# Two graph convolutions, then an edge-attention graph layer with residual outputs

A Trainium2 kernel in raw Bass, and a series of changes to it. Each change is traced through the code, then its result is given.

The 100000 edges form 782 tiles of 128, taken in 98 groups of at most eight, and three passes run over the groups. In each pass the gpsimd engine gathers source rows by indirect DMA into `ring`, which has 21 group slots. The vector engine builds a weighted one-hot `S` per tile in four buffers, and the tensor engine's `sum_group` accumulates rows times `S` into 512-column PSUM banks. The scalar engine evacuates each closed bank; in the first two passes `layer` multiplies it by the layer weight and the vector and scalar engines finish it, while the third pass uses softmax weights that are computed chunk by chunk. Semaphores such as `landed`, `S_built`, `summed`, `evacd` and `l_free` carry the order between engines, and a flag selects a slower fallback after the main path.

## The inputs

The reference program's inputs, by name, type and shape:

~~~text
x: float32 [6250, 128]
src: int32 [100000]
dst: int32 [100000]
edge_attr_128: float32 [100000, 128]
edge_weight: float32 [100000]
L0_gnn_W1: float32 [128, 128]
L0_gnn_b1: float32 [128]
L0_gnn_W2: float32 [128, 128]
L0_gnn_b2: float32 [128]
L1_gnn_fc_w: float32 [128, 128]
L1_gnn_fc_r_w: float32 [128, 128]
L1_gnn_attn_w: float32 [1, 384]
L1_gnn_loop_w: float32 [128, 128]
~~~

## The kernel

This version passes the check below. Parts that the changes do not touch are left out, as marked.

~~~python
import concourse.bass as bass
from concourse import mybir
from contextlib import ExitStack
FP32 = mybir.dt.float32
BF16 = mybir.dt.bfloat16
I32 = mybir.dt.int32
ALU = mybir.AluOpType
ACT = mybir.ActivationFunctionType
AX = mybir.AxisListType
N, E, D = 6250, 100000, 128
P = 128
W = 128
GT = 8
T = -(-E // P)
G = -(-T // GT)
TC = G * GT
EB = -(-T // P)
FT = E // P
FR = E - FT * P
NB = -(-N // P)
NP = NB * P
NLAST = N - (NB - 1) * P
XW = D + 4
BW = 512
NK = -(-NP // BW)
MARGIN = (W - GT) // 2
R = 21
R0 = 20
NS = 4
NR = 4
ND = 16
NJ = 6
CH = [4] * 23 + [2, 2, 2]
HALO = 3 * P
DOFF = 2 * P
DLEN = DOFF + TC * P + 2 * P
FAR = float(1 << 20)
BIG = 1.0e30
EPS = 1.0e-5
SLOPE = 0.01
assert sum(CH) == G and TC - T < GT
def base(t):
    return min(max(GT * t - MARGIN, 0), NP - W)
def tiles(q):
    return range(q * GT, min((q + 1) * GT, T))
def pieces(t):
    b, out = base(t), []
    for k in range(b // BW, (b + W - 1) // BW + 1):
        lo, hi = max(b, k * BW), min(b + W, (k + 1) * BW)
        out.append((k, lo - k * BW, hi - k * BW, lo - b))
    return out
def blocks(k):
    return range(k * BW // P, min((k + 1) * BW // P, NB))
FIRST = [min(t for t in range(T) if any(p[0] == k for p in pieces(t))) for k in range(NK)]
LAST = [max(t for t in range(T) if any(p[0] == k for p in pieces(t))) for k in range(NK)]
CLOSE = [t // GT for t in LAST]
TURN = [q - 3 for q in CLOSE]
CHUNK = [sum(CH[:c]) for c in range(len(CH) + 1)]
LANES = 3
def chunk_of(q):
    return next(c for c in range(len(CH)) if q < CHUNK[c + 1])
def turned_with(q):
    c = chunk_of(q)
    return c + 1 if q + 1 == CHUNK[c + 1] and c + 1 < len(CH) else c
def build(nc, x, src, dst, edge_attr, edge_weight, W1, b1, W2, b2, fc_w, fc_r_w, attn_w, loop_w, out):
    ctx = ExitStack()
    with ctx:
        def sb(name, shape, dt=FP32):
            return ctx.enter_context(nc.sbuf_tensor(name, shape, dt))
        def sem(name):
            return ctx.enter_context(nc.semaphore(name))
        def scratch(name, shape, dt=FP32):
            return nc.dram_tensor(name, shape, dt).ap()
# ... lines 74 to 91 left out
        SR = sb("SR", [P, NS + NR, GT, W])
        S, rh = SR[:, 0:NS], SR[:, NS:NS + NR]
        SH = SR[:, :, :, :].rearrange("p s t w -> p (s t w)").bitcast(BF16).rearrange("p (s t w) -> p s t w", s=ND, t=GT)
        srcC = sb("srcC", [P, TC], I32)
        rankC = sb("rankC", [P, TC])
        ewC = sb("ewC", [P, TC])
# ... lines 98 to 103 left out
        U = sb("U", [P, 4700])
# ... lines 105 to 161 left out
        baseWi, baseW = U[:, 0:TC].bitcast(I32), U[:, TC:2 * TC]
        dcol, wcol, Wm = U[:, 1600:1600 + GT], U[:, 1608:1608 + GT], U[:, 1616:1617]
        stageW = U[:, 1624:1624 + GT].bitcast(I32)
        wred, wdiag, wden = U[:, 1664:1664 + P], U[:, 1792:1792 + 2 * P], U[:, 2048:2048 + NB]
        wtmp = U[:, 2112:2112 + 3 * NB].rearrange("p (k b) -> p k b", k=3)
        wx, wpre, wout, wxT = U[:, 2304:2304 + XW], Lb[:, 0, 0:D], Lb[:, 1, 0:D], Lb[:, 2, 0:D]
        ps = [ctx.enter_context(nc.psum_tensor(f"ps{k}", [P, BW], FP32)) for k in range(8)]
        sems = {}
        def s(name):
            if name not in sems:
                sems[name] = sem(name)
            return sems[name]
        landed = [sem(f"landed{j}") for j in range(LANES)]
        rh_loaded = [sem(f"rh_loaded{j}") for j in range(NR)]
        xres_loaded = [sem(f"xres_loaded{j}") for j in range(2)]
        lo_loaded = [sem(f"lo_loaded{j}") for j in range(2)]
        drows_loaded = [sem(f"drows_loaded{j}") for j in range(2)]
        block = ctx.enter_context(nc.Block())
        def await_rows(eng, p, ts):
            for i in [p * T + t for t in ts][-LANES:]:
                eng.wait_ge(landed[i % LANES], 16 * (i // LANES + 1))
        def rh_turns(d):
            return 16 * (d // NR + 1) + 16 * sum(1 for e in range(d + 1) if e % G == G - 1 and e % NR == d % NR)
        def closed(p, k):
            return p * G + CLOSE[k] + 1
        def any_wide(eng):
            eng.wait_ge(s("flag_made"), 1)
            return eng.If(eng.value_load(flag[0:1, 0:1], min_val=0, max_val=1) != 0)
        def ecols(g):
            return bass.ds(g * GT, GT)
        @block.sync
        def _(sp):
            sp.wait_ge(s("pads_set"), 4)
            def load_rows(dram, tile, loaded, first):
                for b in range(first, EB - 1):
                    sp.dma_start(tile[:, b, :], dram[b * P * P:(b + 1) * P * P].rearrange("(t p) -> t p", p=P)).then_inc(loaded, 16)
                last = FT - (EB - 1) * P
                sp.dma_start(tile[0:last, EB - 1, :], dram[(EB - 1) * P * P:FT * P].rearrange("(t p) -> t p", p=P)).then_inc(loaded, 16)
                sp.dma_start(tile[last:last + 1, EB - 1, 0:FR], dram[FT * P:E].rearrange("(a n) -> a n", a=1)).then_inc(loaded, 16)
# ... lines 201 to 218 left out
            def load_rh(q, slot):
                n = min(GT, FT - q * GT)
                if n < GT:
                    sp.dma_start(rh[0:FR, slot, n, :], edge_attr[FT * P:E, :]).then_inc(rh_loaded[slot], 16)
                sp.dma_start(rh[:, slot, 0:n, :], edge_attr[q * GT * P:(q * GT + n) * P, :].rearrange("(t p) d -> p t d", p=P)
                             ).then_inc(rh_loaded[slot], 16)
            def load_lo(q):
                sp.dma_start(loB[:, q % 2, :], lo_d[q * GT * P:(q + 1) * GT * P].rearrange("(a n) -> a n", a=1).broadcast_to([P, GT * P])
                             ).then_inc(lo_loaded[q % 2], 16)
# ... lines 228 to 243 left out
            def load_xres(k):
                if k >= 2:
                    sp.wait_ge(s("residual_added"), k - 1)
                b0, b1_ = blocks(k)[0], blocks(k)[-1] + 1
                if b1_ * P <= N:
                    sp.dma_start(xres[:, k % 2, 0:b1_ - b0, :], x[b0 * P:b1_ * P, :].rearrange("(b p) d -> p b d", p=P)).then_inc(xres_loaded[k % 2], 16)
                else:
                    sp.dma_start(xres[0:NLAST, k % 2, 0, :], x[b0 * P:N, :]).then_inc(xres_loaded[k % 2], 16)
# ... lines 252 to 259 left out
            def load_drows(c):
                t0, n = CHUNK[c] * GT, min(CHUNK[c + 1] * GT, T) - CHUNK[c] * GT
                first = DOFF + (t0 - 1) * P - 1
                sp.dma_start(dR[0:n, c % 2, :], bass.AP(dpad_d.tensor, first, [[P, n], [1, 386]])).then_inc(drows_loaded[c % 2], 16)
            sp.wait_ge(s("picked"), T)
            sp.wait_ge(s("rh_dotted"), G)
# ... lines 266 to 278 left out
            with any_wide(sp):
# ... lines 280 to 292 left out
                with sp.Fori(0, G - 1) as g:
                    sp.wait_ge(s("wide_group"), g + (4 * G + 1))
                    sp.sem_inc(s("sp_passed"))
                    sp.dma_start(rh[:, 0], edge_attr[bass.ds(g * (GT * P), GT * P), :].rearrange("(t p) d -> p t d", p=P)).then_inc(s("wide_rh"), 16)
                sp.wait_ge(s("wide_group"), 5 * G)
                n = FT - (G - 1) * GT
# ... lines 299 to 305 left out
                    sp.wait_ge(s("wide_out"), b + 1)
                    sp.dma_start(out[b * P:min(N, (b + 1) * P), :], wout[0:min(P, N - b * P), :]).then_inc(s("wide_stored"), 16)
                sp.wait_ge(s("wide_stored"), 16 * NB)
        @block.gpsimd
        def _(pool):
            nc.gpsimd.memset(srcR[:, EB - 1, :], 0).then_inc(s("pads_set"), 1)
            nc.gpsimd.memset(dstR[:, EB - 1, :], int(FAR)).then_inc(s("pads_set"), 1)
            nc.gpsimd.memset(ewR[:, EB - 1, :], 0.0).then_inc(s("pads_set"), 1)
            nc.gpsimd.iota(iota_i[:, :], [[1, P]], base=0, channel_multiplier=0).then_inc(s("iota_made"), 1)
            nc.gpsimd.iota(pidx_i[:, :], [[1, 1]], base=0, channel_multiplier=1).then_inc(s("iota_made"), 1)
            nc.gpsimd.memset(rows[:, NB - 1, 0:D], 0.0).then_inc(s("pads_set"), 1)
            nc.gpsimd.iota(baseI, [[GT, TC]], base=-MARGIN, channel_multiplier=0).then_inc(s("iota_made"), 1)
            def gathers(p, table, width):
                for q in range(G):
                    gg = p * G + q
                    if p == 0 and q == R0:
                        pool.wait_ge(s("x1_stored"), 16 * 7)
                    if p == 0 and q == R - 9:
                        pool.wait_ge(s("setup_done"), 1)
                        pool.wait_ge(s("dpad_stored"), 48)
                    if gg >= R:
                        pool.wait_ge(s("summed"), gg - R + 1)
                    for k, t in enumerate(tiles(q)):
                        i = p * T + t
                        if i >= LANES:
                            pool.wait_ge(landed[i % LANES], 16 * (i // LANES))
                        pool.indirect_dma_start(ring[:, gg % R, k, 0:width], None, (x if p == 0 and q < R0 else table)[:, :],
                                                bass.IndirectOffsetOnAxis(ap=srcC[:, t:t + 1], axis=0)).then_inc(landed[i % LANES], 16)
                    if p == 0 and q == P // GT - 1:
                        pool.wait_ge(s("cols_copied"), 7)
            pool.wait_ge(s("cols_copied"), 1)
            gathers(0, x1_d, D)
            pool.wait_ge(s("h1_stored"), 16 * NK)
            gathers(1, h1_d, D)
            pool.wait_ge(s("x2_stored"), 16 * NK)
            gathers(2, x2_d, XW)
            def wide_gathers(n, phase, table, width, stored):
                pool.wait_ge(stored, 16)
                with pool.Fori(0, G) as g:
                    pool.wait_ge(s("wide_group"), g + (phase * G + 1))
                    pool.sem_inc(s("pool_passed"))
                    nc.gpsimd.tensor_copy(stageW, srcC[:, ecols(g)]).then_inc(s("wide_staged"), 1)
                    pool.wait_ge(s("wide_staged"), g + (n * G + 1))
                    pool.sem_inc(s("pool_passed"))
                    for k in range(GT):
                        pool.indirect_dma_start(wring[:, k, 0:width], None, table[:, :],
                                                bass.IndirectOffsetOnAxis(ap=stageW[:, k:k + 1], axis=0)).then_inc(s("wide_gathered"), 16)
            with any_wide(pool):
                pool.wait_ge(s("out_stored"), 16 * NK)
                nc.gpsimd.iota(baseWi, [[GT, TC]], base=-MARGIN, channel_multiplier=0).then_inc(s("wide_iota"), 1)
                wide_gathers(0, 1, x1_d, D, s("wide_x1_stored"))
# ... lines 357 to 360 left out
        def _(pe):
            pe.wait_ge(s("ident_made"), 1)
            turns = [0]
            def rows_to_cols(tile, first, n):
                i = turns[0]
                turns[0] += 1
                if i >= 4:
                    pe.wait_ge(s("cols_copied"), i - 3)
                for b in range(n):
                    last = nc.tensor.transpose(ps[i % 4][:, b * P:(b + 1) * P], tile[:, first + b, :], ident[:, :])
                last.then_inc(s("cols_ready"), 1)
            pe.wait_ge(s("srcF_made"), 1)
# ... lines 373 to 392 left out
            def clear(bank, m):
                nc.tensor.matmul(bank, zero_h[0:1, 0:m], zero_h[0:1, :], start=True, stop=False)
            def deg_cols(k):
                pe.wait_ge(s("deg_evac"), k + 1)
                for j, b in enumerate(blocks(k)):
                    last = nc.tensor.matmul(ps[5][:, b:b + 1], deg3[:, k % 2, j * P:(j + 1) * P], ones[0:3, 0:1], start=True, stop=True)
                last.then_inc(s("deg_cols"), 1)
            for q in range(G):
                pe.wait_ge(s("deg_onehot"), q + 1)
                for j, t in enumerate(tiles(q)):
                    for k, lo, hi, w0 in pieces(t):
                        if t == FIRST[k]:
# ... lines 405 to 410 left out
                for k in range(NK):
                    if CLOSE[k] == q - 1:
                        deg_cols(k)
            deg_cols(NK - 1)
            def lookup(q):
                pe.wait_ge(s("lo_onehot"), q + 1)
                if q >= 2:
                    pe.wait_ge(s("prod_made"), q - 1)
                for j in range(GT):
                    for part in range(3):
                        last = nc.tensor.matmul(ps[3 + q % 2][:, 64 * j:64 * j + NB], ohL[:, q % 2, j * P:(j + 1) * P], tab[:, part, :],
                                                start=part == 0, stop=part == 2)
                last.then_inc(s("looked_up"), 1)
            def open_bank(p, k):
                if p * NK + k >= 2:
                    pe.wait_ge(s("evacd"), p * NK + k - 1)
                acc = ps[(p * NK + k) % 2]
                clear(acc[:, :], P)
                if p == 2:
                    clear(ps[2 + k % 2][:, :], P)
                    return
                if p == 1:
                    pe.wait_ge(s("h1_made"), k + 1)
                for j, b in enumerate(blocks(k)):
                    nc.tensor.matmul(acc[:, j * P:(j + 1) * P], rows[:, b, 0:D], ident[:, :], start=False, stop=False)
            def sum_group(p, q):
                gg = p * G + q
                await_rows(pe, p, tiles(q))
                if p == 2:
                    pe.wait_ge(rh_loaded[(G + q) % NR], rh_turns(G + q))
                pe.wait_ge(s("S_built"), gg + 1)
                for j, t in enumerate(tiles(q)):
                    for k, lo, hi, w0 in pieces(t):
                        if t == FIRST[k]:
                            open_bank(p, k)
                        last = nc.tensor.matmul(ps[(p * NK + k) % 2][:, lo:hi], ring[:, gg % R, j, 0:D], S[:, gg % NS, j, w0:w0 + hi - lo],
                                                start=False, stop=t == LAST[k])
                        if p == 2:
                            last = nc.tensor.matmul(ps[2 + k % 2][:, lo:hi], rh[:, (G + q) % NR, j, :], S[:, gg % NS, j, w0:w0 + hi - lo],
                                                    start=False, stop=t == LAST[k])
                last.then_inc(s("summed"), 1)
            def layer(p, k, weight):
                gb = p * NK + k
                pe.wait_ge(s("evacd"), gb + 1)
                if gb:
                    pe.wait_ge(s("l_free"), gb)
                for j, b in enumerate(blocks(k)):
                    last = nc.tensor.matmul(ps[2][:, j * P:(j + 1) * P], aggT[:, gb % 2, j * P:(j + 1) * P], weight[:, :], start=True, stop=True)
                last.then_inc(s("l_prod"), 1)
            def s1_rows(k):
                pe.wait_ge(s("diag_made"), k + 1)
                if k:
                    pe.wait_ge(s("s1B_made"), k)
                for j, b in enumerate(blocks(k)):
                    last = nc.tensor.matmul(ps[3][:, j * P:(j + 1) * P], ones[:, :], diag[:, j, :], start=True, stop=True)
                last.then_inc(s("s1_spread"), 1)
            pe.wait_ge(s("tab_split"), 1)
            pe.wait_ge(s("x1_made"), 7)
            pe.wait_ge(s("x1_made_act"), 7)
            lookup(0)
            for q in range(G):
                if q + 1 < R0:
                    lookup(q + 1)
                sum_group(0, q)
                for k in range(NK):
                    if CLOSE[k] == q - 1:
                        layer(0, k, w1)
                if q == R0 + 4:
                    pe.wait_ge(s("odd_found"), 1)
                    nc.tensor.transpose(ps[4][0:1, 0:P], odd[:, 3:4], ident[:, :]).then_inc(s("odd_turned"), 1)
            layer(0, NK - 1, w1)
            for q in range(G):
                sum_group(1, q)
                for k in range(NK):
                    if CLOSE[k] == q - 1:
                        layer(1, k, w2)
                    if CLOSE[k] == q - 3:
                        s1_rows(k)
            layer(1, NK - 1, w2)
            for k in range(NK):
                if CLOSE[k] > G - 4:
                    s1_rows(k)
            def turn_e(c):
                t0, n = CHUNK[c] * GT, min(CHUNK[c + 1] * GT, T) - CHUNK[c] * GT
                pe.wait_ge(s("e_made"), c + 1)
                if c:
                    pe.wait_ge(s("shifted"), c)
                for h in range(3):
                    last = nc.tensor.transpose(ps[4][0:n, h * P:(h + 1) * P], eC[:, t0 + h:t0 + h + n], ident[:, :])
                last.then_inc(s("e_turned"), 1)
            def turn_alpha(c):
                t0, n = CHUNK[c] * GT, min(CHUNK[c + 1] * GT, T) - CHUNK[c] * GT
                pe.wait_ge(s("alpha_rows"), c + 1)
                nc.tensor.transpose(ps[5][:, 0:n], alR[0:n, :], ident[0:n, 0:n]).then_inc(s("alpha_turned"), 1)
            def turn_x(k):
                if k:
                    pe.wait_ge(s("xT_evac"), k)
                for j, b in enumerate(blocks(k)):
                    last = nc.tensor.transpose(ps[7][:, j * P:(j + 1) * P], rows[:, b, 0:D], ident[:, :])
                last.then_inc(s("xT_made"), 1)
            def fin(k):
                return ps[6][:, 0:len(blocks(k)) * P] if k + 1 < NK else ps[7][:, 2 * P:3 * P]
            def begin_out(k):
                pe.wait_ge(s("xT_evac"), k + 1)
                if 0 < k < NK - 1:
                    pe.wait_ge(s("fin_free"), k)
                xT = x2T if k + 1 < NK else tail[:, 0]
                nc.tensor.matmul(fin(k), zero_h[0:1, 0:P], zero_h[0:1, 0:len(blocks(k)) * P], start=True, stop=False)
                for j, b in enumerate(blocks(k)):
                    blk = slice(j * P, (j + 1) * P)
                    nc.tensor.matmul(fin(k)[:, blk], xT[:, blk], wz[:, :], start=False, stop=False)
# ... lines 522 to 557 left out
            def wide_node_sum(at):
                for k in range(GT):
                    last = nc.tensor.matmul(ps[2][:, at:at + 1], S[:, 0, k, :], ones[:, 0:1], start=k == 0, stop=k == GT - 1)
                return last
            def wide_row_sum(a, tile):
                for k in range(GT):
                    last = nc.tensor.matmul(ps[2][:, a * W:(a + 1) * W], tile[:, k, 0:D], S[:, 0, k, :], start=k == 0, stop=k == GT - 1)
                return last
            def wide_agg():
                wide_row_sum(0, wring)
                wide_row_sum(1, rh[:, 0])
                wide_node_sum(2 * W).then_inc(s("wide_summed"), 1)
            def wide_layer(l, weight):
                for b in range(NB):
                    blk = slice(b * P, (b + 1) * P)
                    pe.wait_ge(s("wide_u"), l * NB + b + 1)
                    nc.tensor.transpose(ps[0][:, 0:P], rows[:, b, 0:D], ident[:, :]).then_inc(s("wide_turned"), 1)
                    pe.wait_ge(s("wide_self"), l * NB + b + 1)
                    nc.tensor.matmul(ps[1][:, 0:D], wideA[:, blk], weight[:, :], start=True, stop=True).then_inc(s("wide_prod"), 1)
# ... lines 577 to 599 left out
        def _(act):
            for k in range(NK):
                act.wait_ge(s("deg_summed"), CLOSE[k] + 1)
                if k >= 2:
                    act.wait_ge(s("deg_cols"), k - 1)
# ... lines 605 to 613 left out
            def evacuate(p, k):
# ... lines 615 to 617 left out
                if p == 2:
                    if 0 < k < NK - 1:
                        act.wait_ge(s("fin_prod"), k)
                    ax, ar = (aggx, aggr) if k + 1 < NK else (tail[:, 1], tail[:, 2])
                    nc.scalar.copy(ax[:, 0:n], ps[gb % 2][:, 0:n])
                    nc.scalar.copy(ar[:, 0:n], ps[2 + k % 2][:, 0:n]).then_inc(s("evacd"), 1)
                    return
                if gb >= 2:
                    act.wait_ge(s("l_prod"), gb - 1)
                nc.scalar.copy(aggT[:, gb % 2, 0:n], ps[gb % 2][:, 0:n]).then_inc(s("evacd"), 1)
            act.wait_ge(s("x1_stored"), 16 * 7)
            for k in range(NK):
# ... lines 630 to 636 left out
                act.dma_start(h1_d[b0 * P:b1_ * P, :].rearrange("(b p) d -> p b d", p=P), rows[:, b0:b1_, 0:D]).then_inc(s("h1_stored"), 16)
            def spread_s1(k):
                n = len(blocks(k))
                act.wait_ge(s("s1_spread"), k + 1)
                if k >= 2:
                    act.wait_ge(s("picked"), sum(1 for t in range(T) if (base(t) + W - 1) // BW < k - 1))
                if k:
                    act.wait_ge(s("s1B_made"), k)
                    nc.scalar.copy(s1B[:, k % 2, 0:P], s1B[:, 1 - k % 2, BW:BW + P])
                nc.scalar.copy(s1B[:, k % 2, P:P + n * P], ps[3][:, 0:n * P]).then_inc(s("s1B_made"), 1)
            for k in range(NK):
                evacuate(1, k)
                n = len(blocks(k))
                act.wait_ge(s("l_free"), NK + k + 1)
                nc.scalar.activation(pre[:, k % 2, 0:n, :], pre[:, k % 2, 0:n, :], ACT.Sigmoid).then_inc(s("sigm"), 1)
                act.wait_ge(s("stats_made"), k + 1)
                nc.scalar.activation(sd[:, 0:n], mv[:, 0:n, 1], ACT.Sqrt, bias=epsc[:, 0:1]).then_inc(s("std_made"), 1)
                if k:
                    spread_s1(k - 1)
            spread_s1(NK - 1)
            def copy_x(k):
                n = len(blocks(k))
                act.wait_ge(s("xT_made"), k + 1)
                if 0 < k < NK - 1:
                    act.wait_ge(s("fin_prod"), k)
                if k + 1 < NK:
                    nc.scalar.copy(x2T[:, 0:n * P], ps[7][:, 0:n * P]).then_inc(s("xT_evac"), 1)
                else:
                    nc.scalar.copy(tail[:, 0], ps[7][:, 0:P]).then_inc(s("xT_evac"), 1)
            def at(k):
                return slice(0, len(blocks(k))) if k + 1 < NK else slice(4, 5)
            def root(k):
                act.wait_ge(s("stats_made"), NK + k + 1)
                nc.scalar.activation(sd[:, at(k)], mv[:, at(k), 1], ACT.Sqrt, bias=epsc[:, 0:1]).then_inc(s("std_made"), 1)
            def store(k):
                n = len(blocks(k))
                act.wait_ge(s("out_made"), k + 1)
                b0, b1_ = blocks(k)[0], blocks(k)[-1] + 1
                if b1_ * P <= N:
                    o = outT[:, 0:n * P].rearrange("p (b d) -> p b d", d=D)
                    act.dma_start(out[b0 * P:b1_ * P, :].rearrange("(b p) d -> p b d", p=P), o).then_inc(s("out_stored"), 16)
                else:
                    act.dma_start(out[b0 * P:N, :], tail[0:NLAST, 3]).then_inc(s("out_stored"), 16)
            def exponent(c):
                n = min(CHUNK[c + 1] * GT, T) - CHUNK[c] * GT
                act.wait_ge(s("shifted"), c + 1)
                nc.scalar.activation(ex[0:n, :], ex[0:n, :], ACT.Exp).then_inc(s("e_exp"), 1)
            for c in range(len(CH)):
                exponent(c)
                for k in range(NK - 2):
                    if chunk_of(CLOSE[k] + 6) == c:
                        root(k)
                        store(k)
                if c + 1 == len(CH):
                    nc.scalar.activation(sd[:, 4:5], epsc[:, 0:1], ACT.Sqrt)
                for q in range(G):
# ... lines 693 to 721 left out
        def _(dve):
            v = nc.vector
            steps = [0]
            def link(ins):
                steps[0] += 1
                ins.then_inc(s("dve_step"), 1)
                dve.wait_ge(s("dve_step"), steps[0])
# ... lines 729 to 731 left out
            link(v.tensor_copy(iota[:, :], iota_i[:, :]))
            v.tensor_scalar(ident[:, :], iota[:, :], pidx[:, 0:1], None, ALU.is_equal).then_inc(s("ident_made"), 1)
            dve.wait_ge(s("src0_loaded"), 16)
            v.tensor_copy(srcF[:, 0, :], srcR[:, 0, :]).then_inc(s("srcF_made"), 1)
            link(v.tensor_copy(baseT, baseI))
            link(v.tensor_scalar(baseT, baseT, 0.0, float(NP - W), ALU.max, ALU.min))
            ncol = [0]
            def cols_from(first, n):
                ncol[0] += 1
                dve.wait_ge(s("cols_ready"), ncol[0])
                return slice(first * P, min((first + n) * P, TC)), ps[(ncol[0] - 1) % 4][:, 0:min(n * P, TC - first * P)]
            at, got = cols_from(0, 1)
            v.tensor_copy(srcC[:, at], got).then_inc(s("cols_copied"), 1)
            dve.wait_ge(s("dst_loaded"), 16 * (EB + 1))
            v.tensor_copy(dstF, dstR).then_inc(s("dstF_made"), 1)
# ... lines 747 to 760 left out
            for first, n in ((1, 4), (5, EB - 5)):
                at, got = cols_from(first, n)
                v.tensor_copy(srcC[:, at], got).then_inc(s("cols_copied"), 1)
            v.memset(zero_h[:, :], 0.0)
            v.memset(ones[:, :], 1.0)
# ... lines 766 to 800 left out
            def set_flag():
                dve.wait_ge(s("odd_turned"), 1)
                link(v.tensor_reduce(odd[0:1, 0:1], ps[4][0:1, 0:P], AX.X, ALU.max))
                v.tensor_copy(flag[:, :], odd[0:1, 0:1]).then_inc(s("flag_made"), 1)
# ... lines 805 to 815 left out
            link(v.tensor_scalar(dinv[:, :], ps[5][:, 0:NB], 1.0, None, ALU.add))
            v.tensor_scalar(dtmp[:, 0, :], dinv[:, :], 1e-30, None, ALU.max).then_inc(s("deg_clamped"), 1)
            link(v.tensor_scalar(dtmp[:, 1, :], dinv[:, :], 0.0, None, ALU.is_gt))
            dve.wait_ge(s("deg_root"), 1)
# ... lines 820 to 832 left out
            def build_S(p, q, w):
                gg = p * G + q
                if gg >= NS:
                    dve.wait_ge(s("summed"), gg - NS + 1)
                for j, t in enumerate(tiles(q)):
                    last = v.tensor_scalar(S[:, gg % NS, j, :], iota[:, :], rankC[:, t:t + 1], w[:, t:t + 1], ALU.is_equal, ALU.mult)
                last.then_inc(s("S_built"), 1)
            def lo_onehot(q):
                dve.wait_ge(lo_loaded[q % 2], 16 * (q // 2 + 1))
                if q >= 2:
                    dve.wait_ge(s("looked_up"), q - 1)
                v.tensor_scalar(ohL[:, q % 2, :], loB[:, q % 2, :], pidx[:, 0:1], None, ALU.is_equal).then_inc(s("lo_onehot"), 1)
            def select(q):
                at = slice(q * GT, (q + 1) * GT)
# ... lines 847 to 855 left out
            def rh_dot(d):
                dve.wait_ge(rh_loaded[d % NR], rh_turns(d))
                for j, t in enumerate(tiles(d)):
                    last = v.scalar_tensor_tensor(rh[:, d % NR, j, :], rh[:, d % NR, j, :], 1.0, v2B[:, :], ALU.mult, ALU.mult,
                                                  accum_out=s2C[:, t:t + 1])
                last.then_inc(s("rh_dotted"), 1)
# ... lines 862 to 871 left out
            for q in range(G):
# ... lines 873 to 879 left out
                for k in range(NK):
                    if CLOSE[k] == q - 2:
                        hidden(k)
                q0 = R0 + 8
# ... lines 884 to 886 left out
            for k in range(NK):
                if CLOSE[k] > G - 3:
                    hidden(k)
            def hidden2(k):
                dve.wait_ge(s("l_prod"), NK + k + 1)
                for j, b in enumerate(blocks(k)):
                    last = v.scalar_tensor_tensor(pre[:, k % 2, j, :], ps[2][:, j * P:(j + 1) * P], dinv[:, b:b + 1], b2B[:, :], ALU.mult, ALU.add)
                last.then_inc(s("l_free"), 1)
                n = len(blocks(k))
                dve.wait_ge(s("sigm"), k + 1)
                dve.wait_ge(xres_loaded[k % 2], 16 * (k // 2 + 1))
                v.tensor_tensor(pre[:, k % 2, 0:n, :], pre[:, k % 2, 0:n, :], xres[:, k % 2, 0:n, :], ALU.add).then_inc(s("residual_added"), 1)
                dve.wait_ge(s("residual_added"), k + 1)
                for j in range(n):
                    last = v.bn_stats(bst[:, j, :], pre[:, k % 2, j, :])
                link(last)
                for j in range(n):
                    last = v.bn_aggr(mv[:, j, :], bst[:, j, :])
                last.then_inc(s("stats_made"), 1)
            def normal(k):
                n = len(blocks(k))
                dve.wait_ge(s("std_made"), k + 1)
                link(v.reciprocal(rs[:, 0:n], sd[:, 0:n]))
                for j, b in enumerate(blocks(k)):
                    last = v.tensor_scalar(rows[:, b, 0:D], pre[:, k % 2, j, :], mv[:, j, 0:1], rs[:, j:j + 1], ALU.subtract, ALU.mult)
                link(last)
                for j, b in enumerate(blocks(k)):
                    last = v.scalar_tensor_tensor(pre[:, k % 2, j, :], rows[:, b, 0:D], 1.0, v0B[:, :], ALU.mult, ALU.mult,
                                                  accum_out=rows[:, b, D:D + 1])
                last.then_inc(s("x2_made"), 1)
                if k:
                    dve.wait_ge(s("s1_spread"), k)
                for j, b in enumerate(blocks(k)):
                    last = v.scalar_tensor_tensor(diag[:, j, :], rows[:, b, 0:D], 1.0, v1B[:, :], ALU.mult, ALU.mult, accum_out=s1n[:, b:b + 1])
                link(last)
                for j, b in enumerate(blocks(k)):
                    last = v.tensor_scalar(diag[:, j, :], ident[:, :], s1n[:, b:b + 1], None, ALU.mult)
                last.then_inc(s("diag_made"), 1)
            def pick(t):
                k = (base(t) + W - 1) // BW
                at = P + base(t) - k * BW
                dve.wait_ge(s("s1B_made"), k + 1)
                if t >= NJ:
                    dve.wait_ge(s("picked"), t - NJ + 1)
                v.scalar_tensor_tensor(junk[:, t % NJ, :], iota[:, :], rankC[:, t:t + 1], s1B[:, k % 2, at:at + W], ALU.is_equal, ALU.mult,
                                       accum_out=s1C[:, t:t + 1]).then_inc(s("picked"), 1)
            dve.wait_ge(s("h1_stored"), 16 * NK)
            done = 0
            for q in range(G):
                build_S(1, q, ewC)
                for k in range(NK):
                    if CLOSE[k] == q - 2:
                        hidden2(k)
                    if CLOSE[k] == q - 3:
                        normal(k)
                end = sum(1 for t in range(T) for k in ((base(t) + W - 1) // BW,) if k + 1 < NK and CLOSE[k + 1] <= q - 5)
                for t in range(done, min(end, done + 10)):
                    pick(t)
                done = max(done, min(end, done + 10))
            for k in range(NK):
                if CLOSE[k] > G - 3:
                    hidden2(k)
                if CLOSE[k] > G - 4:
                    normal(k)
            for t in range(done, T):
                pick(t)
            dve.wait_ge(s("picked"), T)
            v.memset(eC[:, 0:1], 0.0)
            v.memset(eC[:, T + 1:TC + 2], 0.0)
            link(v.tensor_tensor(s1C[:, 0:T], s1C[:, 0:T], s2C[:, 0:T], ALU.add))
            lanes2 = ring[:, :, :, :].rearrange("p s t d -> p (s t) d")
            def scores(c):
                a, b = CHUNK[c] * GT + (c > 0), min(CHUNK[c + 1] * GT + 1, T)
                await_rows(dve, 2, range(a, b))
                at = a
                while at < b:
                    place = (2 * G + at // GT) % R * GT + at % GT
                    n = min(b - at, R * GT - place)
                    last = v.tensor_tensor(eC[:, 1 + at:1 + at + n], lanes2[:, place:place + n, D], s1C[:, at:at + n], ALU.add)
                    at += n
                link(last)
                v.scalar_tensor_tensor(eC[:, 1 + a:1 + b], eC[:, 1 + a:1 + b], SLOPE, eC[:, 1 + a:1 + b], ALU.mult, ALU.max
                                       ).then_inc(s("e_made"), 1)
            def segments(c):
                n = min(CHUNK[c + 1] * GT, T) - CHUNK[c] * GT
                dve.wait_ge(drows_loaded[c % 2], 16 * (c // 2 + 1))
                v.tensor_tensor(same[0:n, :], dR[0:n, c % 2, 1:386], dR[0:n, c % 2, 0:385], ALU.is_equal).then_inc(s("penned"), 1)
                dve.wait_ge(s("penned"), c + 1)
                link(v.tensor_scalar(pen[0:n, :], same[0:n, :], -1.0, BIG, ALU.add, ALU.mult))
            def maxima(c):
                n = min(CHUNK[c + 1] * GT, T) - CHUNK[c] * GT
                e = ps[4][0:n, 0:HALO]
                dve.wait_ge(s("e_turned"), c + 1)
                link(v.tensor_tensor_scan(mx[0:n, :], pen[0:n, 0:HALO], e, -BIG, ALU.add, ALU.max))
                link(v.tensor_tensor_scan(mxr[0:n, ::-1], pen[0:n, 1:HALO + 1][:, ::-1], mx[0:n, ::-1], -BIG, ALU.add, ALU.max))
                v.tensor_tensor(ex[0:n, :], e, mxr[0:n, :], ALU.subtract).then_inc(s("shifted"), 1)
            def alphas(c):
                n = min(CHUNK[c + 1] * GT, T) - CHUNK[c] * GT
                dve.wait_ge(s("e_exp"), c + 1)
                link(v.tensor_tensor_scan(den[0:n, :], same[0:n, 0:HALO], ex[0:n, :], 0.0, ALU.mult, ALU.add))
                link(v.tensor_tensor_scan(denr[0:n, ::-1], pen[0:n, 1:HALO + 1][:, ::-1], den[0:n, ::-1], -BIG, ALU.add, ALU.max))
                link(v.reciprocal(denr[0:n, P:2 * P], denr[0:n, P:2 * P]))
                v.tensor_tensor(alR[0:n, :], ex[0:n, P:2 * P], denr[0:n, P:2 * P], ALU.mult).then_inc(s("alpha_rows"), 1)
            def alpha_cols(c):
                t0, n = CHUNK[c] * GT, min(CHUNK[c + 1] * GT, T) - CHUNK[c] * GT
                dve.wait_ge(s("alpha_turned"), c + 1)
                link(v.tensor_copy(alC[:, t0:t0 + n], ps[5][:, 0:n]))
            def at(k):
                return slice(0, len(blocks(k))) if k + 1 < NK else slice(4, 5)
            def summed_up(k):
                n = len(blocks(k))
                return (pre2[:, 0:n * P] if k + 1 < NK else tail[:, 4]).rearrange("p (b d) -> p b d", d=D)
# ... lines 999 to 1042 left out
            def across(col):
                return col.unsqueeze(2).broadcast_to([P, GT, W])
            def wide_group(g, phase):
                dve.wait_ge(s("wide_added"), g * NB + (phase * G * NB + 1))
                dve.sem_inc(s("dve_passed"))
                v.tensor_copy(dcol, dstC[:, ecols(g)]).then_inc(s("wide_group"), 1)
                dve.wait_ge(s("wide_group"), g + (phase * G + 1))
                dve.sem_inc(s("dve_passed"))
            def wide_sums(ph, phase, add):
                with dve.Fori(0, G) as g:
# ... lines 1053 to 1056 left out
                    with dve.Fori(0, NB) as r:
# ... lines 1058 to 1062 left out
                        add(r)
                        v.tensor_scalar(dcol, dcol, float(P), None, ALU.subtract).then_inc(s("wide_added"), 1)
                        dve.wait_ge(s("wide_added"), g * NB + r + (phase * G * NB + 2))
                        dve.sem_inc(s("dve_passed"))
            def wide_add(target, got):
                return v.tensor_tensor(target, target, got, ALU.add)
# ... lines 1069 to 1082 left out
            def wide_stats(n):
                link(v.bn_stats(bst[:, 0, :], wpre))
                v.bn_aggr(mv[:, 0, :], bst[:, 0, :]).then_inc(s("wide_stats"), 1)
                dve.wait_ge(s("wide_std"), n + 2)
                link(v.reciprocal(rs[:, 0:1], sd[:, 0:1]))
            def wide_normal(b, res, ready, dest):
                dve.wait_ge(ready, b + 1)
                dve.wait_ge(s("wide_xr"), 16 * (b + 1))
                v.tensor_tensor(wpre, wpre, res, ALU.add).then_inc(s("wide_res"), 1)
                dve.wait_ge(s("wide_res"), b + 1)
                wide_stats(b)
                link(v.tensor_scalar(dest, wpre, mv[:, 0, 0:1], rs[:, 0:1], ALU.subtract, ALU.mult))
            with any_wide(dve):
# ... lines 1096 to 1104 left out
                link(v.tensor_scalar(dinv[:, :], dinv[:, :], 1.0, None, ALU.add))
                v.tensor_scalar(wtmp[:, 0, :], dinv[:, :], 1e-30, None, ALU.max).then_inc(s("wide_clamped"), 1)
                link(v.tensor_scalar(wtmp[:, 1, :], dinv[:, :], 0.0, None, ALU.is_gt))
                dve.wait_ge(s("wide_std"), 1)
# ... lines 1109 to 1125 left out
                with dve.Fori(0, G) as g:
# ... lines 1127 to 1133 left out
                    with dve.Fori(0, NB) as r:
# ... lines 1135 to 1143 left out
                        v.tensor_tensor(wideA[:, bass.ds(r * P, P)], wideA[:, bass.ds(r * P, P)], wred, ALU.max)
                        v.tensor_scalar(dcol, dcol, float(P), None, ALU.subtract).then_inc(s("wide_added"), 1)
                        dve.wait_ge(s("wide_added"), g * NB + r + (3 * G * NB + 2))
                        dve.sem_inc(s("dve_passed"))
                dve.wait_ge(s("wide_x2_stored"), 16)
                dve.sem_inc(s("wide_maxed"), 1)
                for b in range(NB):
# ... lines 1151 to 1155 left out
                    v.tensor_scalar(wdiag[:, 0:P], ident[:, :], s1n[:, b:b + 1], None, ALU.mult)
                    v.tensor_scalar(wdiag[:, P:2 * P], ident[:, :], Wm, None, ALU.mult).then_inc(s("wide_diag"), 1)
                    dve.wait_ge(s("wide_prod"), 2 * NB + b + 1)
                    v.tensor_copy(wideC[:, blk], ps[1][:, 0:P])
# ... lines 1160 to 1164 left out
                with dve.Fori(0, G) as g:
# ... lines 1166 to 1169 left out
                    with dve.Fori(0, NB) as r:
# ... lines 1171 to 1180 left out
                        dve.sem_inc(s("dve_passed"))
                        v.tensor_scalar(z, z, 0.0, None, ALU.min).then_inc(s("wide_z"), 1)
                        v.tensor_tensor(S[:, 0], iotaB, across(dcol), ALU.is_equal).then_inc(s("wide_soft"), 1)
                        dve.wait_ge(s("wide_soft"), step + 4)
# ... lines 1185 to 1190 left out
                        wide_add(wideB[:, bass.ds(r * P, P)], ps[2][:, W:2 * W])
                        wide_add(wden[:, bass.ds(r, 1)], ps[2][:, 2 * W:2 * W + 1]).then_inc(s("wide_soft"), 1)
                        dve.wait_ge(s("wide_soft"), step + 5)
                        dve.sem_inc(s("dve_passed"))
                        v.tensor_scalar(dcol, dcol, float(P), None, ALU.subtract).then_inc(s("wide_added"), 1)
                        dve.wait_ge(s("wide_added"), g * NB + r + (4 * G * NB + 2))
                        dve.sem_inc(s("dve_passed"))
# ... lines 1198 to 1213 left out
_INS = ['x', 'src', 'dst', 'edge_attr_128', 'edge_weight', 'L0_gnn_W1', 'L0_gnn_b1', 'L0_gnn_W2', 'L0_gnn_b2', 'L1_gnn_fc_w', 'L1_gnn_fc_r_w', 'L1_gnn_attn_w', 'L1_gnn_loop_w']
_OUTS = [((6250, 128), 'float32')]
def kernel(**inputs):
# ... lines 1217 to 1222 left out
    for name in _INS:
        a = _np.ascontiguousarray(inputs[name])
        arrays[f"in_{name}_dram"] = a
        args.append(nc.dram_tensor(f"in_{name}_dram", a.shape, _mybir.dt.from_np(a.dtype), kind="ExternalInput").ap())
    for i, (shape, dtype) in enumerate(_OUTS):
        dt = _mybir.dt.from_np(_np.dtype(dtype))
        args.append(nc.dram_tensor(f"out_{i}_dram", shape, dt, kind="ExternalOutput").ap())
# ... lines 1230 to 1234 left out
~~~

## The check

Each version is built for the chip and then run in the instruction-level simulator with its race detector on. The run must end, and the outputs must be finite and agree with the reference within bounds. A version can fail by a data race (a PSUM bank conflict among them), a semaphore race, a deadlock, NaN or inf, wrong values, a read of memory that it has not written, or a refusal by the build. The simulator fills memory that was never written with NaN and refuses most reads of bytes that still belong to an earlier tile.

## Change 1, to the kernel above

~~~diff
--- before.py
+++ after.py
@@ -56,7 +56,10 @@
 CLOSE = [t // GT for t in LAST]
 TURN = [q - 3 for q in CLOSE]
 CHUNK = [sum(CH[:c]) for c in range(len(CH) + 1)]
-LANES = 3
+STARTS = {CHUNK[c]: c for c in range(1, len(CH))}
+NF = 8
+PACE = 3
+assert all(CHUNK[c + NF] - CHUNK[c] >= R for c in range(len(CH) - NF))
 def chunk_of(q):
     return next(c for c in range(len(CH)) if q < CHUNK[c + 1])
 def turned_with(q):
@@ -171,15 +174,17 @@
             if name not in sems:
                 sems[name] = sem(name)
             return sems[name]
-        landed = [sem(f"landed{j}") for j in range(LANES)]
+        gathered = [sem(f"gathered{j}") for j in range(R)]
         rh_loaded = [sem(f"rh_loaded{j}") for j in range(NR)]
         xres_loaded = [sem(f"xres_loaded{j}") for j in range(2)]
         lo_loaded = [sem(f"lo_loaded{j}") for j in range(2)]
         drows_loaded = [sem(f"drows_loaded{j}") for j in range(2)]
+        first_landed = [sem(f"first_landed{j}") for j in range(NF)]
         block = ctx.enter_context(nc.Block())
-        def await_rows(eng, p, ts):
-            for i in [p * T + t for t in ts][-LANES:]:
-                eng.wait_ge(landed[i % LANES], 16 * (i // LANES + 1))
+        def landed(gg):
+            return sum(16 * (len(tiles(g % G)) - (g >= 2 * G and g - 2 * G in STARTS)) for g in range(gg % R, gg + 1, R))
+        def first_turns(c):
+            return 16 * len(range(c, 0, -NF))
         def rh_turns(d):
             return 16 * (d // NR + 1) + 16 * sum(1 for e in range(d + 1) if e % G == G - 1 and e % NR == d % NR)
         def closed(p, k):
@@ -315,6 +320,7 @@
             nc.gpsimd.iota(pidx_i[:, :], [[1, 1]], base=0, channel_multiplier=1).then_inc(s("iota_made"), 1)
             nc.gpsimd.memset(rows[:, NB - 1, 0:D], 0.0).then_inc(s("pads_set"), 1)
             nc.gpsimd.iota(baseI, [[GT, TC]], base=-MARGIN, channel_multiplier=0).then_inc(s("iota_made"), 1)
+            sent = []
             def gathers(p, table, width):
                 for q in range(G):
                     gg = p * G + q
@@ -326,11 +332,14 @@
                     if gg >= R:
                         pool.wait_ge(s("summed"), gg - R + 1)
                     for k, t in enumerate(tiles(q)):
-                        i = p * T + t
-                        if i >= LANES:
-                            pool.wait_ge(landed[i % LANES], 16 * (i // LANES))
+                        landing = first_landed[STARTS[q] % NF] if p == 2 and k == 0 and q in STARTS else gathered[gg % R]
+                        earlier = [g for g in sent[-PACE:-PACE + 1] if g[0] // G == p]
+                        for g, j in earlier:
+                            if not (p == 2 and j == 0 and g - 2 * G in STARTS):
+                                pool.wait_ge(gathered[g % R], landed(g) - 16 * (len(tiles(g % G)) - 1 - j))
+                        sent.append((gg, k))
                         pool.indirect_dma_start(ring[:, gg % R, k, 0:width], None, (x if p == 0 and q < R0 else table)[:, :],
-                                                bass.IndirectOffsetOnAxis(ap=srcC[:, t:t + 1], axis=0)).then_inc(landed[i % LANES], 16)
+                                                bass.IndirectOffsetOnAxis(ap=srcC[:, t:t + 1], axis=0)).then_inc(landing, 16)
                     if p == 0 and q == P // GT - 1:
                         pool.wait_ge(s("cols_copied"), 7)
             pool.wait_ge(s("cols_copied"), 1)
@@ -435,8 +444,10 @@
                     nc.tensor.matmul(acc[:, j * P:(j + 1) * P], rows[:, b, 0:D], ident[:, :], start=False, stop=False)
             def sum_group(p, q):
                 gg = p * G + q
-                await_rows(pe, p, tiles(q))
+                pe.wait_ge(gathered[gg % R], landed(gg))
                 if p == 2:
+                    if q in STARTS:
+                        pe.wait_ge(first_landed[STARTS[q] % NF], first_turns(STARTS[q]))
                     pe.wait_ge(rh_loaded[(G + q) % NR], rh_turns(G + q))
                 pe.wait_ge(s("S_built"), gg + 1)
                 for j, t in enumerate(tiles(q)):
@@ -956,8 +967,11 @@
             link(v.tensor_tensor(s1C[:, 0:T], s1C[:, 0:T], s2C[:, 0:T], ALU.add))
             lanes2 = ring[:, :, :, :].rearrange("p s t d -> p (s t) d")
             def scores(c):
+                for q in range(CHUNK[c], CHUNK[c + 1]):
+                    dve.wait_ge(gathered[(2 * G + q) % R], landed(2 * G + q))
+                if c + 1 < len(CH):
+                    dve.wait_ge(first_landed[(c + 1) % NF], first_turns(c + 1))
                 a, b = CHUNK[c] * GT + (c > 0), min(CHUNK[c + 1] * GT + 1, T)
-                await_rows(dve, 2, range(a, b))
                 at = a
                 while at < b:
                     place = (2 * G + at // GT) % R * GT + at % GT
~~~

The change replaces the three rotating `landed` semaphores with one `gathered` semaphore per ring slot plus `first_landed` for chunk-opening tiles, and paces `gathers` by waiting on the gather issued `PACE` places earlier. Two things are to be checked: whether each pacing wait on `gathered` can be met only by the gathers it counts, and whether the waits in `scores` cover every `ring` row it reads.

In the first pass group 0 sends its eight gathers to `gathered[0]`, 16 increments each. Before the fourth is issued, `sent` holds `(0, 0)`, `(0, 1)` and `(0, 2)`, and `sent[-PACE:-PACE + 1]` picks `(0, 0)`. `landed(0)` is 128, so the wait asks for 128 - 16 * 7 = 16. No wait stood between the three gathers, so all three can be in flight on that semaphore. The Trainium skill, "DMA: Bandwidth & Descriptors", says that a DMA's engines finish independently, each adding 1, and that two DMAs sharing a semaphore fill each other's count. The second or third gather can therefore supply the 16, which is a semaphore race. A chip would only be paced loosely, since `sum_group` and `scores` ask for full counts before they read `ring`.

`scores(c)` reads from tile `CHUNK[c] * GT + (c > 0)` through tile `CHUNK[c + 1] * GT`, or 781. The chunk's `gathered` waits cover all but the next chunk's opening tile, and `first_landed[(c + 1) % NF]` covers that. This place holds; the pacing wait decides.

Verdict: it fails with a semaphore race.

Result: the version failed with a semaphore race.

~~~text
SemaphoreRace: Pool (I-1011) waits for semaphore $100 gathered0 >= 16, which can be met by Pool (I-1002) (incremented it to 16) and also by Pool (I-1008) (incremented it to 48): on hardware the wait may pass after either.
~~~

## Change 2, to the kernel above

~~~diff
--- before.py
+++ after.py
@@ -56,7 +56,9 @@
 CLOSE = [t // GT for t in LAST]
 TURN = [q - 3 for q in CLOSE]
 CHUNK = [sum(CH[:c]) for c in range(len(CH) + 1)]
-LANES = 3
+STARTS = {CHUNK[c]: c for c in range(1, len(CH))}
+NF = 8
+assert all(CHUNK[c + NF] - CHUNK[c] >= R for c in range(len(CH) - NF))
 def chunk_of(q):
     return next(c for c in range(len(CH)) if q < CHUNK[c + 1])
 def turned_with(q):
@@ -171,15 +173,17 @@
             if name not in sems:
                 sems[name] = sem(name)
             return sems[name]
-        landed = [sem(f"landed{j}") for j in range(LANES)]
+        gathered = [sem(f"gathered{j}") for j in range(R)]
         rh_loaded = [sem(f"rh_loaded{j}") for j in range(NR)]
         xres_loaded = [sem(f"xres_loaded{j}") for j in range(2)]
         lo_loaded = [sem(f"lo_loaded{j}") for j in range(2)]
         drows_loaded = [sem(f"drows_loaded{j}") for j in range(2)]
+        first_landed = [sem(f"first_landed{j}") for j in range(NF)]
         block = ctx.enter_context(nc.Block())
-        def await_rows(eng, p, ts):
-            for i in [p * T + t for t in ts][-LANES:]:
-                eng.wait_ge(landed[i % LANES], 16 * (i // LANES + 1))
+        def landed(gg):
+            return sum(16 * (len(tiles(g % G)) - (g >= 2 * G and g - 2 * G in STARTS)) for g in range(gg % R, gg + 1, R))
+        def first_turns(c):
+            return 16 * len(range(c, 0, -NF))
         def rh_turns(d):
             return 16 * (d // NR + 1) + 16 * sum(1 for e in range(d + 1) if e % G == G - 1 and e % NR == d % NR)
         def closed(p, k):
@@ -326,11 +330,9 @@
                     if gg >= R:
                         pool.wait_ge(s("summed"), gg - R + 1)
                     for k, t in enumerate(tiles(q)):
-                        i = p * T + t
-                        if i >= LANES:
-                            pool.wait_ge(landed[i % LANES], 16 * (i // LANES))
+                        landing = first_landed[STARTS[q] % NF] if p == 2 and k == 0 and q in STARTS else gathered[gg % R]
                         pool.indirect_dma_start(ring[:, gg % R, k, 0:width], None, (x if p == 0 and q < R0 else table)[:, :],
-                                                bass.IndirectOffsetOnAxis(ap=srcC[:, t:t + 1], axis=0)).then_inc(landed[i % LANES], 16)
+                                                bass.IndirectOffsetOnAxis(ap=srcC[:, t:t + 1], axis=0)).then_inc(landing, 16)
                     if p == 0 and q == P // GT - 1:
                         pool.wait_ge(s("cols_copied"), 7)
             pool.wait_ge(s("cols_copied"), 1)
@@ -435,8 +437,10 @@
                     nc.tensor.matmul(acc[:, j * P:(j + 1) * P], rows[:, b, 0:D], ident[:, :], start=False, stop=False)
             def sum_group(p, q):
                 gg = p * G + q
-                await_rows(pe, p, tiles(q))
+                pe.wait_ge(gathered[gg % R], landed(gg))
                 if p == 2:
+                    if q in STARTS:
+                        pe.wait_ge(first_landed[STARTS[q] % NF], first_turns(STARTS[q]))
                     pe.wait_ge(rh_loaded[(G + q) % NR], rh_turns(G + q))
                 pe.wait_ge(s("S_built"), gg + 1)
                 for j, t in enumerate(tiles(q)):
@@ -956,8 +960,11 @@
             link(v.tensor_tensor(s1C[:, 0:T], s1C[:, 0:T], s2C[:, 0:T], ALU.add))
             lanes2 = ring[:, :, :, :].rearrange("p s t d -> p (s t) d")
             def scores(c):
+                for q in range(CHUNK[c], CHUNK[c + 1]):
+                    dve.wait_ge(gathered[(2 * G + q) % R], landed(2 * G + q))
+                if c + 1 < len(CH):
+                    dve.wait_ge(first_landed[(c + 1) % NF], first_turns(c + 1))
                 a, b = CHUNK[c] * GT + (c > 0), min(CHUNK[c + 1] * GT + 1, T)
-                await_rows(dve, 2, range(a, b))
                 at = a
                 while at < b:
                     place = (2 * G + at // GT) % R * GT + at % GT
~~~

The change replaces the three rotating `landed` semaphores, and the issue-time waits on them, with one `gathered` semaphore per ring slot plus `first_landed` semaphores for chunk-opening tiles. Two things are to be checked: whether every wait on `gathered` asks for all increments then outstanding on it, and whether a `first_landed` semaphore is reused only after both its waiters have passed.

`landed(gg)` adds 16 for every gather sent to slot `gg % R` up to group `gg`, leaving out the opening tiles that go to `first_landed`. The slot's next user, group `gg + 21`, first waits for `summed` at `gg + 1`. The tensor engine raises that count only at the end of the `sum_group` that has waited for `landed(gg)`, so nothing later is in flight there. `scores` waits for the same totals ahead of its reads. The kernel already ordered a slot's refill behind those reads through `summed` alone, and that line stays.

Chunks `c` and `c + 8` share a `first_landed` semaphore, and their opening groups lie at least 28 apart, the least at `c` = 17. A gather waits until the group 21 places earlier is summed, which is at least seven groups past the earlier opening. That opening's `sum_group`, with its wait, is then over. `scores(c - 1)` waits before reading the same row, hence before the same count. `first_turns(c)` is 16 per opening sent so far.

Verdict: it passes the check.

Result: the version passed the check.

## Change 3, on top of change 2

~~~diff
--- before.py
+++ after.py
@@ -58,6 +58,7 @@
 CHUNK = [sum(CH[:c]) for c in range(len(CH) + 1)]
 STARTS = {CHUNK[c]: c for c in range(1, len(CH))}
 NF = 8
+LATE = {(G - 2, k): 0 for k in range(4, 8)} | {(G - 1, 3): 1, (G - 1, 4): 1, (G - 1, 5): 2}
 assert all(CHUNK[c + NF] - CHUNK[c] >= R for c in range(len(CH) - NF))
 def chunk_of(q):
     return next(c for c in range(len(CH)) if q < CHUNK[c + 1])
@@ -179,11 +180,19 @@
         lo_loaded = [sem(f"lo_loaded{j}") for j in range(2)]
         drows_loaded = [sem(f"drows_loaded{j}") for j in range(2)]
         first_landed = [sem(f"first_landed{j}") for j in range(NF)]
+        late_landed = [sem(f"late_landed{j}") for j in range(3)]
         block = ctx.enter_context(nc.Block())
+        def apart(gg, k):
+            p, q = gg // G, gg % G
+            if p == 2:
+                return ("first", STARTS[q]) if k == 0 and q in STARTS else None
+            return ("late", LATE[q, k]) if (q, k) in LATE else None
         def landed(gg):
-            return sum(16 * (len(tiles(g % G)) - (g >= 2 * G and g - 2 * G in STARTS)) for g in range(gg % R, gg + 1, R))
+            return sum(16 for g in range(gg % R, gg + 1, R) for k in range(len(tiles(g % G))) if not apart(g, k))
         def first_turns(c):
             return 16 * len(range(c, 0, -NF))
+        def late_turns(p, j):
+            return 16 * (p + 1) * sum(1 for i in LATE.values() if i == j)
         def rh_turns(d):
             return 16 * (d // NR + 1) + 16 * sum(1 for e in range(d + 1) if e % G == G - 1 and e % NR == d % NR)
         def closed(p, k):
@@ -330,7 +339,11 @@
                     if gg >= R:
                         pool.wait_ge(s("summed"), gg - R + 1)
                     for k, t in enumerate(tiles(q)):
-                        landing = first_landed[STARTS[q] % NF] if p == 2 and k == 0 and q in STARTS else gathered[gg % R]
+                        landing = gathered[gg % R]
+                        if p == 2 and k == 0 and q in STARTS:
+                            landing = first_landed[STARTS[q] % NF]
+                        if p < 2 and (q, k) in LATE:
+                            landing = late_landed[LATE[q, k]]
                         pool.indirect_dma_start(ring[:, gg % R, k, 0:width], None, (x if p == 0 and q < R0 else table)[:, :],
                                                 bass.IndirectOffsetOnAxis(ap=srcC[:, t:t + 1], axis=0)).then_inc(landing, 16)
                     if p == 0 and q == P // GT - 1:
@@ -444,6 +457,8 @@
                     pe.wait_ge(rh_loaded[(G + q) % NR], rh_turns(G + q))
                 pe.wait_ge(s("S_built"), gg + 1)
                 for j, t in enumerate(tiles(q)):
+                    if p < 2 and (q, j) in LATE:
+                        pe.wait_ge(late_landed[LATE[q, j]], late_turns(p, LATE[q, j]))
                     for k, lo, hi, w0 in pieces(t):
                         if t == FIRST[k]:
                             open_bank(p, k)
@@ -477,7 +492,7 @@
                     lookup(q + 1)
                 sum_group(0, q)
                 for k in range(NK):
-                    if CLOSE[k] == q - 1:
+                    if CLOSE[k] == (q if k == NK - 2 else q - 1):
                         layer(0, k, w1)
                 if q == R0 + 4:
                     pe.wait_ge(s("odd_found"), 1)
@@ -486,7 +501,7 @@
             for q in range(G):
                 sum_group(1, q)
                 for k in range(NK):
-                    if CLOSE[k] == q - 1:
+                    if CLOSE[k] == (q if k == NK - 2 else q - 1):
                         layer(1, k, w2)
                     if CLOSE[k] == q - 3:
                         s1_rows(k)
@@ -655,9 +670,10 @@
                 nc.scalar.activation(pre[:, k % 2, 0:n, :], pre[:, k % 2, 0:n, :], ACT.Sigmoid).then_inc(s("sigm"), 1)
                 act.wait_ge(s("stats_made"), k + 1)
                 nc.scalar.activation(sd[:, 0:n], mv[:, 0:n, 1], ACT.Sqrt, bias=epsc[:, 0:1]).then_inc(s("std_made"), 1)
-                if k:
+                if 0 < k < NK - 2:
                     spread_s1(k - 1)
-            spread_s1(NK - 1)
+            for k in range(NK - 3, NK):
+                spread_s1(k)
             def copy_x(k):
                 n = len(blocks(k))
                 act.wait_ge(s("xT_made"), k + 1)
@@ -918,6 +934,7 @@
                     last = v.scalar_tensor_tensor(pre[:, k % 2, j, :], rows[:, b, 0:D], 1.0, v0B[:, :], ALU.mult, ALU.mult,
                                                   accum_out=rows[:, b, D:D + 1])
                 last.then_inc(s("x2_made"), 1)
+            def dst_scores(k):
                 if k:
                     dve.wait_ge(s("s1_spread"), k)
                 for j, b in enumerate(blocks(k)):
@@ -952,6 +969,9 @@
                     hidden2(k)
                 if CLOSE[k] > G - 4:
                     normal(k)
+            for k in range(NK):
+                if CLOSE[k] > G - 4:
+                    dst_scores(k)
             for t in range(done, T):
                 pick(t)
             dve.wait_ge(s("picked"), T)
~~~

The change adds `late_landed` semaphores for the `LATE` gathers, issues `layer` for bank `NK - 2` earlier, defers the last `spread_s1` calls and splits `dst_scores` from `normal`. Two things are to be checked: whether `diag_made` is raised for each bank before `s1_rows` needs it, and whether `landed` and `late_turns` match the increments sent.

The vector engine calls `dst_scores(k)` only after its loop over all 98 groups, and only where `CLOSE[k] > G - 4`. `CLOSE` is 8 for bank 0, 96 for bank 11 and 97 for bank 12, so banks 11 and 12 alone qualify. The tensor engine calls `s1_rows(0)` after `sum_group(1, 11)` and waits for `diag_made` at 1, with `summed` at 98 + 12 = 110. Group 12 of the pass stands behind that wait. On the vector engine `build_S(1, 16)` is group 114 and waits for `summed` at 111, and the first `dst_scores` lies behind it. Each engine waits for the other: a deadlock. The two calls would also bring `diag_made` only to 2 against 13, but the engines stop before that shortfall is met.

In passes 0 and 1 the gathers sent to `late_landed` number four, two and one per pass, and `late_turns` asks for 64, 32 and 16 times `p + 1`. `apart` removes exactly those from `landed`. This place holds.

Verdict: it deadlocks.

Result: the version deadlocked.

~~~text
DeadlockException: Deadlock detected!
simulate(): machine quiescent with 33 timeline(s) still parked — deadlock:
  core 0 I-11723: parked on DeviceAcquire { device: Engine { engine: PE, component: WAIT_STAGE }, role: OTHER, parts: DeviceParts { mask: 65535, mode: 0 } }
  core 0 I-11723: parked on SemWait { wait: SyncWait { sync_type: semaphore, id: 212, ant_name: Some("diag_made"), wait_mode: sem_ge_imm, wait_value: Some(1), wait_reg: None }, receive_overhead_ns: 29 }
  core 0 I-11724: parked on DeviceAcquire { device: Engine { engine: PE, component: WAIT_STAGE }, role: OTHER, parts: DeviceParts { mask: 65535, mode: 0 } }
  core 0 I-11725: parked on DeviceAcquire { device: Engine { engine: PE, component: WAIT_STAGE }, role: OTHER, parts: DeviceParts { mask: 65535, mode: 0 } }
[cut]
~~~

## Change 4, to the kernel above

~~~diff
--- before.py
+++ after.py
@@ -482,7 +482,7 @@
             for q in range(G):
                 sum_group(1, q)
                 for k in range(NK):
-                    if CLOSE[k] == q - 1:
+                    if CLOSE[k] == (q if k == NK - 2 else q - 1):
                         layer(1, k, w2)
                     if CLOSE[k] == q - 3:
                         s1_rows(k)
~~~

The change issues `layer(1, NK - 2, w2)` directly after the `sum_group` that closes that bank, instead of one group later. Two things are to be checked: whether `evacuate(1, NK - 2)` can raise `evacd` without any later tensor-engine work, and whether `hidden2` has finished reading `ps[2]` for the previous bank before this `layer` writes it.

Bank `NK - 2` is 11, `CLOSE[11]` is 96 and `gb` is 24. `closed(1, 11)` is 195, which `summed` reaches when `sum_group(1, 96)` ends. `evacuate(1, 11)` also waits for `l_prod` at 23, raised by `layer(1, 9)` at step 81. The scalar engine comes to it after its `k` = 10 turn. That turn needs `hidden2(10)`, called at vector step 90 on the product of `layer(1, 10)` from step 89. It also needs `spread_s1(9)`, which takes `s1_rows(9)` from step 83 and 504 picks, all issued by vector step 83. Every item precedes the moved call, so `evacd` reaches 25 without later tensor work.

`layer` writes `ps[2]` only after `pe.wait_ge(s("l_free"), gb)`, here at 24. `hidden2(10)` attaches that increment to its last read of `ps[2]`, and the scalar engine's `NK + k + 1` gives the same 24 for bank 10. At step 97 no bank matches the new condition, and `layer(1, NK - 1, w2)` follows the loop. Each bank is multiplied once, in order.

Verdict: it passes the check.

Result: the version passed the check.

## Change 5, on top of change 2

~~~diff
--- before.py
+++ after.py
@@ -58,6 +58,7 @@
 CHUNK = [sum(CH[:c]) for c in range(len(CH) + 1)]
 STARTS = {CHUNK[c]: c for c in range(1, len(CH))}
 NF = 8
+LATE = {(G - 2, k): 0 for k in range(4, 8)} | {(G - 1, 3): 1, (G - 1, 4): 1, (G - 1, 5): 2}
 assert all(CHUNK[c + NF] - CHUNK[c] >= R for c in range(len(CH) - NF))
 def chunk_of(q):
     return next(c for c in range(len(CH)) if q < CHUNK[c + 1])
@@ -179,11 +180,19 @@
         lo_loaded = [sem(f"lo_loaded{j}") for j in range(2)]
         drows_loaded = [sem(f"drows_loaded{j}") for j in range(2)]
         first_landed = [sem(f"first_landed{j}") for j in range(NF)]
+        late_landed = [sem(f"late_landed{j}") for j in range(3)]
         block = ctx.enter_context(nc.Block())
+        def apart(gg, k):
+            p, q = gg // G, gg % G
+            if p == 2:
+                return ("first", STARTS[q]) if k == 0 and q in STARTS else None
+            return ("late", LATE[q, k]) if (q, k) in LATE else None
         def landed(gg):
-            return sum(16 * (len(tiles(g % G)) - (g >= 2 * G and g - 2 * G in STARTS)) for g in range(gg % R, gg + 1, R))
+            return sum(16 for g in range(gg % R, gg + 1, R) for k in range(len(tiles(g % G))) if not apart(g, k))
         def first_turns(c):
             return 16 * len(range(c, 0, -NF))
+        def late_turns(p, j):
+            return 16 * (p + 1) * sum(1 for i in LATE.values() if i == j)
         def rh_turns(d):
             return 16 * (d // NR + 1) + 16 * sum(1 for e in range(d + 1) if e % G == G - 1 and e % NR == d % NR)
         def closed(p, k):
@@ -330,7 +339,11 @@
                     if gg >= R:
                         pool.wait_ge(s("summed"), gg - R + 1)
                     for k, t in enumerate(tiles(q)):
-                        landing = first_landed[STARTS[q] % NF] if p == 2 and k == 0 and q in STARTS else gathered[gg % R]
+                        landing = gathered[gg % R]
+                        if p == 2 and k == 0 and q in STARTS:
+                            landing = first_landed[STARTS[q] % NF]
+                        if p < 2 and (q, k) in LATE:
+                            landing = late_landed[LATE[q, k]]
                         pool.indirect_dma_start(ring[:, gg % R, k, 0:width], None, (x if p == 0 and q < R0 else table)[:, :],
                                                 bass.IndirectOffsetOnAxis(ap=srcC[:, t:t + 1], axis=0)).then_inc(landing, 16)
                     if p == 0 and q == P // GT - 1:
@@ -444,6 +457,8 @@
                     pe.wait_ge(rh_loaded[(G + q) % NR], rh_turns(G + q))
                 pe.wait_ge(s("S_built"), gg + 1)
                 for j, t in enumerate(tiles(q)):
+                    if p < 2 and (q, j) in LATE:
+                        pe.wait_ge(late_landed[LATE[q, j]], late_turns(p, LATE[q, j]))
                     for k, lo, hi, w0 in pieces(t):
                         if t == FIRST[k]:
                             open_bank(p, k)
@@ -477,7 +492,7 @@
                     lookup(q + 1)
                 sum_group(0, q)
                 for k in range(NK):
-                    if CLOSE[k] == q - 1:
+                    if CLOSE[k] == (q if k == NK - 2 else q - 1):
                         layer(0, k, w1)
                 if q == R0 + 4:
                     pe.wait_ge(s("odd_found"), 1)
@@ -486,7 +501,7 @@
             for q in range(G):
                 sum_group(1, q)
                 for k in range(NK):
-                    if CLOSE[k] == q - 1:
+                    if CLOSE[k] == (q if k == NK - 2 else q - 1):
                         layer(1, k, w2)
                     if CLOSE[k] == q - 3:
                         s1_rows(k)
@@ -655,9 +670,10 @@
                 nc.scalar.activation(pre[:, k % 2, 0:n, :], pre[:, k % 2, 0:n, :], ACT.Sigmoid).then_inc(s("sigm"), 1)
                 act.wait_ge(s("stats_made"), k + 1)
                 nc.scalar.activation(sd[:, 0:n], mv[:, 0:n, 1], ACT.Sqrt, bias=epsc[:, 0:1]).then_inc(s("std_made"), 1)
-                if k:
+                if 0 < k < NK - 2:
                     spread_s1(k - 1)
-            spread_s1(NK - 1)
+            for k in range(NK - 3, NK):
+                spread_s1(k)
             def copy_x(k):
                 n = len(blocks(k))
                 act.wait_ge(s("xT_made"), k + 1)
@@ -918,6 +934,7 @@
                     last = v.scalar_tensor_tensor(pre[:, k % 2, j, :], rows[:, b, 0:D], 1.0, v0B[:, :], ALU.mult, ALU.mult,
                                                   accum_out=rows[:, b, D:D + 1])
                 last.then_inc(s("x2_made"), 1)
+            def dst_scores(k):
                 if k:
                     dve.wait_ge(s("s1_spread"), k)
                 for j, b in enumerate(blocks(k)):
@@ -943,6 +960,7 @@
                         hidden2(k)
                     if CLOSE[k] == q - 3:
                         normal(k)
+                        dst_scores(k)
                 end = sum(1 for t in range(T) for k in ((base(t) + W - 1) // BW,) if k + 1 < NK and CLOSE[k + 1] <= q - 5)
                 for t in range(done, min(end, done + 10)):
                     pick(t)
@@ -952,6 +970,9 @@
                     hidden2(k)
                 if CLOSE[k] > G - 4:
                     normal(k)
+            for k in range(NK):
+                if CLOSE[k] > G - 4:
+                    dst_scores(k)
             for t in range(done, T):
                 pick(t)
             dve.wait_ge(s("picked"), T)
~~~

The change adds `late_landed` semaphores for the `LATE` gathers, issues `layer` for bank `NK - 2` earlier, defers the last `spread_s1` calls, and splits `dst_scores` from `normal`, calling it in the loop and afterwards. Two things are to be checked: whether `landed` and `late_turns` match the increments sent, and whether the waits among `dst_scores`, `s1_rows` and `spread_s1` form no cycle.

In passes 0 and 1, group 96's gathers at places 4 to 7 and group 97's at 3, 4 and 5 go to `late_landed`, as four, two and one gathers. `late_turns` asks for 64, 32 and 16 times `p + 1`, the totals sent, ahead of each tile's matmuls. `apart` drops exactly those places from `landed`, and in pass 2 only the chunk openings, as the issuing lines do. The counts agree.

`dst_scores` runs for banks 0 to 10 at step `CLOSE[k] + 3`, where the tensor engine calls `s1_rows(k)`, and for 11 and 12 after the loop. The only wait of `dst_scores(11)` on another engine is for `s1_rows(10)`, from step 91. `spread_s1(10)` needs that, `hidden2(12)`, which stands ahead of `dst_scores(11)`, and 568 picks, all issued by step 91. It lets `s1_rows(11)` run, which frees `dst_scores(12)`. `spread_s1(11)` then needs 632 picks, from banks up to 9, and `spread_s1(12)` needs 696, up to bank 10. Their `s1B` rows are already made, so no cycle closes.

Verdict: it passes the check.

Result: the version passed the check.
